# A change to a kernel

A Trainium2 kernel in raw Bass. Each change is traced through the code before it is run; then its result is given, and at the end why.

## The inputs

From the reference program:

~~~python
kernel_name = 'mk_perceiver_d4_seqx_r2_40ef1f'
~~~

The reference program's inputs, by name, type and shape:

~~~text
x: float32 [8, 64, 512]
ctx_1024: float32 [8, 512, 512]
mask_BxSxS2_ff0: float32 [8, 64, 512]
L0_xattn_Wq: float32 [512, 512]
L0_xattn_bq: float32 [512]
L0_xattn_Wk: float32 [512, 512]
L0_xattn_bk: float32 [512]
L0_xattn_Wv: float32 [512, 512]
L0_xattn_bv: float32 [512]
L0_xattn_Wo: float32 [512, 512]
L0_xattn_bo: float32 [512]
L0_attn_w_qkv: float32 [1536, 512]
L0_attn_w_proj: float32 [512, 512]
L0_ffn_ln_scale: float32 [512]
L0_ffn_ln_bias: float32 [512]
L0_ffn_gate_w: float32 [8, 512]
L0_ffn_Wg: float32 [8, 512, 1024]
L0_ffn_Wu: float32 [8, 512, 1024]
L0_ffn_Wd: float32 [8, 1024, 512]
L0_ffn_sWg: float32 [512, 1024]
L0_ffn_sWu: float32 [512, 1024]
L0_ffn_sWd: float32 [1024, 512]
L1_xattn_Wq: float32 [512, 512]
L1_xattn_Wk: float32 [512, 512]
L1_xattn_Wv: float32 [512, 512]
L1_xattn_Wo: float32 [512, 512]
L1_xattn_pre_g: float32 [512]
L1_xattn_pre_b: float32 [512]
L1_xattn_ln_g: float32 [512]
L1_xattn_ln_b: float32 [512]
L1_attn_in_proj_W: float32 [4096, 512]
L1_attn_in_proj_b: float32 [4096]
L1_attn_conv_w: float32 [1024, 4]
L1_attn_conv_b: float32 [1024]
L1_attn_dyn_W: float32 [96, 1024]
L1_attn_dyn_b: float32 [96]
L1_attn_dt_c: float32 [32]
L1_attn_selB_W: float32 [64, 1024]
L1_attn_selC_W: float32 [64, 1024]
L1_attn_seldt_W: float32 [32, 1024]
L1_attn_beta_W: float32 [32, 1024]
L1_attn_beta_b: float32 [32]
L1_attn_rg_W: float32 [32, 1024]
L1_attn_rg_b: float32 [32]
L1_attn_ug_W: float32 [32, 1024]
L1_attn_ug_b: float32 [32]
L1_attn_Q_W: float32 [2048, 1024]
L1_attn_out_W: float32 [512, 1024]
L1_attn_D: float32 [1024]
L1_attn_rms_w: float32 [512]
L1_attn_gn_w: float32 [1024]
L1_attn_gn_b: float32 [1024]
L1_ffn_gate_W: float32 [512, 4]
L1_ffn_gate_b: float32 [4]
L1_ffn_W1: float32 [4, 512, 512]
L1_ffn_b1: float32 [4, 512]
L1_ffn_g1: float32 [4, 512]
L1_ffn_be1: float32 [4, 512]
L1_ffn_W2: float32 [4, 512, 512]
L1_ffn_b2: float32 [4, 512]
L1_ffn_g2: float32 [4, 512]
L1_ffn_be2: float32 [4, 512]
L2_xattn_Wq: float32 [512, 512]
L2_xattn_bq: float32 [512]
L2_xattn_Wk: float32 [512, 512]
L2_xattn_bk: float32 [512]
L2_xattn_Wv: float32 [512, 512]
L2_xattn_bv: float32 [512]
L2_attn_ln1_g: float32 [2, 512]
L2_attn_ln1_b: float32 [2, 512]
L2_attn_wq: float32 [2, 512, 512]
L2_attn_bq: float32 [2, 512]
L2_attn_wk: float32 [2, 512, 512]
L2_attn_bk: float32 [2, 512]
L2_attn_wv: float32 [2, 512, 512]
L2_attn_bv: float32 [2, 512]
L2_attn_wo: float32 [2, 512, 512]
L2_attn_bo: float32 [2, 512]
L2_attn_ln2_g: float32 [2, 512]
L2_attn_ln2_b: float32 [2, 512]
L2_attn_w1: float32 [2, 512, 2048]
L2_attn_b1: float32 [2, 2048]
L2_attn_w2: float32 [2, 2048, 512]
L2_attn_b2: float32 [2, 512]
L2_attn_lnf_g: float32 [512]
L2_attn_lnf_b: float32 [512]
L2_ffn_Wg: float32 [512, 8]
L2_ffn_W1: float32 [8, 512, 2048]
L2_ffn_W2: float32 [8, 2048, 512]
L3_xattn_Wq: float32 [512, 512]
L3_xattn_bq: float32 [512]
L3_xattn_Wk: float32 [512, 512]
L3_xattn_bk: float32 [512]
L3_xattn_Wv: float32 [512, 512]
L3_xattn_bv: float32 [512]
L3_xattn_Wo: float32 [512, 512]
L3_xattn_bo: float32 [512]
L3_attn_Wq: float32 [512, 512]
L3_attn_bq: float32 [512]
L3_attn_Wk: float32 [512, 512]
L3_attn_bk: float32 [512]
L3_attn_Wv: float32 [512, 512]
L3_attn_bv: float32 [512]
L3_attn_Wo: float32 [512, 512]
L3_attn_bo: float32 [512]
L3_attn_W1: float32 [512, 2048]
L3_attn_b1: float32 [2048]
L3_attn_W2: float32 [2048, 512]
L3_attn_b2: float32 [512]
L3_attn_g1: float32 [512]
L3_attn_beta1: float32 [512]
L3_attn_g2: float32 [512]
L3_attn_beta2: float32 [512]
L3_ffn_gate_w: float32 [32, 512]
L3_ffn_gate_b: float32 [32]
L3_ffn_w1: float32 [32, 513, 2048]
L3_ffn_w2: float32 [32, 2049, 512]
~~~

## The kernel

This version passes the check below. Parts that the changes do not touch are left out, as marked.

~~~python
from contextlib import ExitStack, contextmanager
import numpy as np
import concourse.bass as bass
from concourse import mybir
F32 = mybir.dt.float32
ACT = mybir.ActivationFunctionType
ALU = mybir.AluOpType
X = mybir.AxisListType.X
P = 128
B, S, D = 8, 64, 512
N = B * S
T = N // P
C = D // P
SK = 512
KC = SK // P
class Signal:
    times = 1
    def __init__(self, sem):
        self.sem, self.made, self.base = sem, 0, 0
    def up(self, n=1):
        self.made += n * Signal.times
        return self.sem, n
    def at(self, n):
        return self.sem, self.base + n
@contextmanager
def repeat(eng, n):
    with eng.Fori(0, n) as i:
        Signal.times = n
        yield i
        Signal.times = 1
class Chain:
    def __init__(self, eng, steps, i=0, per=0):
        self.eng, self.steps, self.i, self.per = eng, steps, i, per
        self.start = steps.made
        self.n = 0
    def __call__(self, ins):
        ins.then_inc(*self.steps.up())
        self.n += 1
        self.eng.wait_ge(self.steps.sem, self.start + self.n + (self.i * self.per if self.per else 0))
    def end(self):
        assert not self.per or self.n == self.per, (self.n, self.per)
class Machine:
    def __init__(self, nc, ctx, d):
        self.nc, self.ctx, self.d = nc, ctx, d
        self.marks, self.idle = {}, []
        self.count = 0
        self.x = self.sb("x_tokens", [P, T, D])
        self.y = self.sb("normed_tokens", [P, T, D])
        self.yT = self.sb("normed_features", [P, C, N])
        self.ident = self.sb("identity", [P, P])
        self.ones = self.sb("ones_row", [1, P])
        self.minus_half = self.sb("minus_half", [P, T])
        self.stats = self.sb("stats", [P, T, 6])
        self.mv = self.sb("mean_var", [P, T, 2])
        self.den = self.sb("var_eps", [P, T])
        self.rstd = self.sb("rstd", [P, T])
        self.ps = ctx.enter_context(nc.psum_tensor("banks", [P, 8, 512], F32))
    def sb(self, name, shape):
        return self.ctx.enter_context(self.nc.sbuf_tensor(name, shape, F32))
    @contextmanager
    def local(self, **shapes):
        with ExitStack() as s:
            self.count += 1
            yield [s.enter_context(self.nc.sbuf_tensor(f"{n}_{self.count}", sh, F32)) for n, sh in shapes.items()]
    def sig(self, name):
        if name not in self.marks:
            if not self.idle:
                self.count += 1
                self.idle.append(Signal(self.ctx.enter_context(self.nc.semaphore(f"{name}_{self.count}"))))
            s = self.idle.pop()
# ... lines 71 to 76 stand in the diff
    @contextmanager
    def block(self, *credits):
        for s in self.marks.values():
            s.base = s.made
        if credits:
            with self.nc.Block() as b:
                @b.gpsimd
                def _(pool):
                    for signal, n in credits:
                        pool.sem_inc(*signal.up(n))
        with self.nc.Block() as b:
            yield b
def constants(m):
    made, x_landed = m.sig("constants_made"), m.sig("x_landed")
    with m.block() as block:
        @block.gpsimd
        def _(pool):
            step = Chain(pool, made)
            step(pool.memset(m.ident[:], 0.0))
            step(pool.affine_select(out=m.ident[:], in_=m.ident[:], compare_op=ALU.not_equal, fill=1.0,
                                    base=0, pattern=[[-1, P]], channel_multiplier=1))
# ... lines 98 to 100 left out
        def _(sp):
            sp.dma_start(m.x[:], m.d["x"]).then_inc(*x_landed.up(16))
            sp.wait_ge(*x_landed.at(16))
def start_loads(sp, ahead):
    for signal, *pairs in (ahead if isinstance(ahead, list) else [ahead] if ahead else []):
        for dst, src in pairs:
            sp.dma_start(dst, src).then_inc(*signal.up(16))
# ... lines 108 to 112 left out
def normalise(m, dst, src, eps, rms=False, dstT=None, scale=None, bias=None, ahead=None, vectors=None):
    summed, ready, rooted = m.sig("moments_step"), m.sig("variance_ready"), m.sig("rstd_ready")
    normed, turned = m.sig("tile_normed"), m.sig("turned")
    with m.block() as block:
        send(block, ahead)
        landed = (vectors.sem, vectors.made) if vectors else None
        def take(eng, c):
            eng.wait_ge(*turned.at(c + 1))
            if eng is m.nc.scalar:
                m.nc.scalar.activation(dstT[:, c, :], m.ps[:, c, :], ACT.Identity,
                                       bias=0.0 if bias is None else bias[:, c:c + 1],
                                       scale=1.0 if scale is None else scale[:, c:c + 1])
# ... lines 125 to 132 left out
        def _(dve):
# ... lines 134 to 155 left out
            if dstT is not None:
                if landed:
                    dve.wait_ge(*landed)
# ... lines 159 to 164 left out
        if dstT is not None:
            @block.tensor
            def _(pe):
                for c in range(C):
# ... lines 169 to 172 left out
                    ins.then_inc(*turned.up())
            @block.scalar
            def _(act):
                if landed:
                    act.wait_ge(*landed)
                for c in range(0, C, 2):
                    take(act, c)
def linear_features(m, outs, kchunks=C, sent=None, ahead=None, beside=None):
    landed = [m.sig(f"weights_landed_{i}") for i in range(len(outs))]
# ... lines 182 to 184 left out
    with m.block() as block:
        first = (sent.sem, sent.made) if sent else landed[0].at(16)
        @block.sync
        def _(sp):
            for o, (_, w, buf, _, _, _) in enumerate(outs):
                if o or not sent:
                    sp.dma_start(buf[:], w).then_inc(*landed[o].up(16))
            start_loads(sp, ahead)
        @block.tensor
        def _(pe):
            for n, (o, mm) in enumerate(work):
                _, _, buf, srcT, _, _ = outs[o]
                if mm == 0:
                    pe.wait_ge(*(landed[o].at(16) if o else first))
# ... lines 199 to 206 left out
        def take(eng, mine, signal):
            for n, (o, mm) in enumerate(work):
                if on_act[n] != mine:
                    continue
                dstT, _, _, _, bias, f = outs[o]
                eng.wait_ge(*product.at(n + 1))
                if mine:
                    eng.activation(dstT[:, mm, :], m.ps[:, n % 4, :], f,
                                   bias=0.0 if bias is None else bias[:, mm:mm + 1]).then_inc(*signal.up())
# ... lines 216 to 230 left out
def linear_tokens(m, dst, srcT, w, buf, kchunks, brow=None, add=None, sent=None, ahead=None):
    landed, product = m.sig("weights_landed_0"), m.sig("tokens_product")
# ... lines 233 to 271 left out
def cross_attention(m, oT, qT, hd, scale, wkb, wvb, ctxT, kbias=None, vbias=None, mask=None, clip=None, knorm=None,
                    ahead=None):
# ... lines 274 to 276 left out
    R = 4
# ... lines 278 to 284 left out
    turned, turned_taken, attended, o_taken = s("probs_turned"), s("probs_turned_taken"), s("attended"), s("attended_taken")
# ... lines 286 to 289 left out
    with m.local(kT=[P, 2, C, SK], v=[P, 2, KC, D], q2=[P, 2, J, P],
                 pr=[P, R, SK], prT=[P, 2, KC, P], sc=[P, 2, SK], col=[P, 2, J, 4],
                 extra=[P, few, SK], extraT=[P, C if knorm else 1, SK]) as \
            (kT, v, q2, pr, prT, sc, col, extra, extraT), \
            m.block((o_taken, 1), (turned_taken, 2)) as block:
        ps = m.ps
# ... lines 296 to 564 left out
def self_attention(m, oT, qT, kT, v, scale, clip=None, bound=None, custom=False, ahead=None):
    H, hd, R = 16, 32, 4
    s = m.sig
    scored, scores_taken, step_s = s("self_scored"), s("self_scores_taken"), s("self_step")
    centred, powered, inverted, zeroed = s("self_centred"), s("self_exp"), s("self_sum_inverted"), s("self_zeroed")
    probs_ready = s("self_probs_ready")
    turned, turned_taken = s("self_turned"), s("self_turned_taken")
    attended, o_taken = s("self_attended"), s("self_attended_taken")
    with m.local(sc=[P, 3, H, S], bd=[P, 2, H, P], prT=[P, 2, H, P], col=[P, 3, 3, H]) as (sc, bd, prT, col), \
            m.block() as block:
        ps = m.ps
# ... lines 576 to 580 left out
        def _(pe):
# ... lines 582 to 590 left out
            def turn_probs(t):
                pe.wait_ge(*probs_ready.at(t + 1))
                for g in range(R):
# ... lines 594 to 598 left out
                    ins.then_inc(*turned.up())
            def attend(t):
                pe.wait_ge(*turned_taken.at(R * t + R))
                if t >= 1:
                    pe.wait_ge(*o_taken.at(t))
# ... lines 604 to 619 left out
        def _(act):
            def take_scores(t):
# ... lines 622 to 624 left out
                for half in range(2):
                    rows = slice(64 * half, 64 * half + 64)
                    src = ps[rows, 0:R, :].rearrange("p r (c n) -> p r c n", c=R)[:, :, :, 64 * half:64 * half + 64]
                    act.activation(sc[rows, t % 3, :, :].rearrange("p (r c) n -> p r c n", r=R), src, ACT.Copy,
                                   scale=scale).then_inc(*scores_taken.up())
            def power(t):
                act.wait_ge(*centred.at(t + 1))
                act.activation(sc[:, t % 3, :, :], sc[:, t % 3, :, :], ACT.Exp).then_inc(*powered.up())
            def take_turned(t):
                for g in range(R):
                    act.wait_ge(*turned.at(R * t + g + 1))
                    if g == 0 and t >= 2:
                        act.wait_ge(*attended.at(t - 1))
                    act.activation(prT[:, t % 2, R * g:R * g + R, :].rearrange("p g n -> p (g n)"), ps[:, 4 + g % 2, :],
                                   ACT.Copy).then_inc(*turned_taken.up())
# ... lines 640 to 648 left out
        def _(dve):
            step = Chain(dve, step_s)
            def wide(a):
                return a.unsqueeze(2).to_broadcast([P, H, S])
            def rows_of(a):
                return a.unsqueeze(1).to_broadcast([P, H, S])
            def centre(t):
# ... lines 656 to 662 left out
                dve.tensor_tensor(w, w, wide(col[:, t % 3, 0, :]), ALU.subtract).then_inc(*centred.up())
            def finish(t):
                w = sc[:, t % 3, :, :]
                dve.wait_ge(*powered.at(t + 1))
# ... lines 667 to 669 left out
                if custom:
# ... lines 671 to 674 left out
                    dve.reciprocal(col[:, t % 3, 2, :], col[:, t % 3, 1, :]).then_inc(*inverted.up())
                else:
                    dve.reciprocal(col[:, t % 3, 2, :], col[:, t % 3, 1, :]).then_inc(*inverted.up())
                dve.wait_ge(*inverted.at(t + 1))
                if t >= 2:
                    dve.wait_ge(*turned.at(R * t - R))
# ... lines 681 to 691 left out
            def take_output(t):
                dve.wait_ge(*attended.at(t + 1))
                dve.tensor_copy(oT[:, :, t * P:(t + 1) * P],
                                ps[:, 6, :].rearrange("p (c n) -> p c n", c=C)).then_inc(*o_taken.up())
# ... lines 696 to 704 left out
def L0_xattn(m):
    d = m.d
    vectors, out_sent = m.sig("vectors_and_Wq"), m.sig("Wo_sent")
    with m.local(qT=[P, C, N], oT=[P, C, N], w=[P, C, D], bv=[P, D], bo=[P, D], b=[P, 2, C],
                 wkb=[P, C, D], wvb=[P, C, D], ctxT=[P, 2, C, SK]) as (qT, oT, w, bv, bo, b, wkb, wvb, ctxT):
# ... lines 710 to 717 left out
def L0_attn(m):
    d = m.d
    q_sent, v_sent, out_sent = m.sig("Wq_and_masks_sent"), m.sig("Wv_sent"), m.sig("Wo_sent")
    with m.local(qT=[P, C, N], kT=[P, C, N], v=[P, T, D], w=[P, C, D], w2=[P, C, D], w3=[P, C, D],
# ... lines 722 to 724 left out
                            (kT, d["L0_attn_w_k"], w2, m.yT, None, ACT.Identity)], sent=q_sent,
                        ahead=(v_sent, (w3[:], d["L0_attn_w_v"])))
        linear_tokens(m, v, m.yT, None, w3, C, sent=v_sent, ahead=(out_sent, (w[:], d["L0_attn_w_proj"])))
        self_attention(m, m.yT, qT, kT, v, 32 ** -0.5, 100.0, bound[:], custom=True)
        linear_tokens(m, m.x, m.yT, None, w, C, add=m.x, sent=out_sent)
def L3_xattn(m):
    d = m.d
    vectors, out_sent = m.sig("vectors_and_Wq"), m.sig("Wo_sent")
    with m.local(qT=[P, C, N], oT=[P, C, N], w=[P, C, D], bv=[P, D], bo=[P, D], b=[P, 2, C],
                 wkb=[P, C, D], wvb=[P, C, D], ctxT=[P, 2, C, SK]) as (qT, oT, w, bv, bo, b, wkb, wvb, ctxT):
        normalise(m, m.y, m.x, 1e-5, dstT=m.yT, ahead=(
            vectors, (w[:], d["L3_xattn_Wq"]), (b[:, 0, :], d["L3_xattn_bq"]), (b[:, 1, :], d["L3_xattn_bk"]),
            (bv[:], d["L3_xattn_bv"].partition_broadcast(P)), (bo[:], d["L3_xattn_bo"].partition_broadcast(P))))
        linear_features(m, [(qT, None, w, m.yT, b[:, 0, :], ACT.Identity)], sent=vectors,
                        ahead=first_loads(m, wkb, wvb, ctxT, d["L3_xattn_Wk"], d["L3_xattn_Wv"]))
# ... lines 740 to 746 stand in the diff
        @block.tensor
        def _(pe):
# ... lines 749 to 758 stand in the diff
    with m.local(sc=[P, T, E], one=[P, T], cmp=[P, T, E, E], eq=[P, T, E, E], sel=[P, T, E]) as \
            (sc, one, cmp, eq, sel), m.block() as block:
        @block.scalar
        def _(act):
            act.wait_ge(*centred.at(1))
            act.activation(sc[:], sc[:], ACT.Exp).then_inc(*powered.up())
        @block.vector
        def _(dve):
            step = Chain(dve, step_s)
            wide = lambda a: a.unsqueeze(2).to_broadcast([P, T, E])
            step(dve.tensor_copy(sc[:], m.ps[:, 0, 0:T * E].rearrange("p (t e) -> p t e", t=T)))
            step(dve.tensor_reduce(one[:], sc[:], X, ALU.max))
            dve.tensor_tensor(sc[:], sc[:], wide(one[:]), ALU.subtract).then_inc(*centred.up())
            dve.wait_ge(*powered.at(1))
            if normal:
                step(dve.tensor_reduce(one[:], sc[:], X, ALU.add))
                step(dve.reciprocal(one[:], one[:]))
                step(dve.tensor_tensor(sc[:], sc[:], wide(one[:]), ALU.mult))
            for t in range(T):
                mine = sc[:, t, :].unsqueeze(2).to_broadcast([P, E, E])
                other = sc[:, t, :].unsqueeze(1).to_broadcast([P, E, E])
                dve.tensor_tensor(cmp[:, t], other, mine, ALU.is_gt)
                step(dve.tensor_tensor(eq[:, t], other, mine, ALU.is_equal))
                step(dve.tensor_tensor(eq[:, t], eq[:, t], before, ALU.mult))
            step(dve.tensor_tensor(cmp[:], cmp[:], eq[:], ALU.add))
            step(dve.tensor_reduce(sel[:], cmp[:], X, ALU.add))
            step(dve.tensor_scalar(sel[:], sel[:], float(k), None, ALU.is_lt))
            step(dve.tensor_tensor(w[:, :, 0:E], sc[:], sel[:], ALU.mult))
            if renormal:
                step(dve.tensor_reduce(one[:], w[:, :, 0:E], X, ALU.add))
                step(dve.tensor_scalar(one[:], one[:], eps, None, ALU.add))
                step(dve.reciprocal(one[:], one[:]))
                step(dve.tensor_tensor(w[:, :, 0:E], w[:, :, 0:E], wide(one[:]), ALU.mult))
# ... lines 792 to 868 stand in the diff
    vectors, out_sent = m.sig("vectors_and_Wq"), m.sig("Wo_sent")
    with m.local(qT=[P, C, N], oT=[P, C, N], w=[P, C, D], pre=[P, 2, C], ln=[P, 2, C], rows=[P, 2, D],
                 wkb=[P, C, D], wvb=[P, C, D], ctxT=[P, 2, C, SK]) as (qT, oT, w, pre, ln, rows, wkb, wvb, ctxT):
        normalise(m, m.y, m.x, 1e-5, ahead=(
             vectors, (pre[:, 0, :], d["L1_xattn_pre_g"]), (pre[:, 1, :], d["L1_xattn_pre_b"]),
             (ln[:, 0, :], d["L1_xattn_ln_g"]), (ln[:, 1, :], d["L1_xattn_ln_b"]),
             (rows[:, 0, :], d["L1_xattn_ln_g_row"].partition_broadcast(P)),
             (rows[:, 1, :], d["L1_xattn_ln_b_row"].partition_broadcast(P)), (w[:], d["L1_xattn_Wq"])))
        normalise(m, m.y, m.y, 1e-5, dstT=m.yT, scale=pre[:, 0, :], bias=pre[:, 1, :], vectors=vectors)
        linear_features(m, [(qT, None, w, m.yT, None, ACT.Identity)], sent=vectors,
                        ahead=first_loads(m, wkb, wvb, ctxT, d["L1_xattn_Wk"], d["L1_xattn_Wv"]))
        cross_attention(m, oT, qT, 64, 1.0 / temp, wkb, wvb, ctxT,
                        clip=10000.0 * temp, knorm=(pre[:, 0, :], pre[:, 1, :]), ahead=(out_sent, (w[:], d["L1_xattn_Wo"])))
        turn_back(m, m.y, oT)
        normalise(m, m.y, m.y, 1e-5, dstT=m.yT, scale=ln[:, 0, :], bias=ln[:, 1, :])
        product, gelu_done, step_s = m.sig("tokens_product"), m.sig("gelu_done"), m.sig("gelu_step")
        with m.block() as block:
            @block.tensor
            def _(pe):
                pe.wait_ge(out_sent.sem, out_sent.made)
# ... lines 889 to 907 left out
def turn_back(m, dst, srcT):
    turned = m.sig("turned")
    with m.block() as block:
        @block.tensor
        def _(pe):
            for t in range(T):
                for c in range(C):
                    ins = pe.transpose(m.ps[:, t, c * P:(c + 1) * P], srcT[:, c, t * P:(t + 1) * P], m.ident[:])
                ins.then_inc(*turned.up())
        @block.vector
        def _(dve):
            for t in range(T):
                dve.wait_ge(*turned.at(t + 1))
                dve.tensor_copy(dst[:, t, :], m.ps[:, t, :])
def L1_ffn(m):
    d, E = m.d, 4
    s = m.sig
    vectors, first_sent = s("gate_vectors"), s("first_expert_sent")
    w1_landed, w2_landed = s("e1_landed"), s("e2_landed")
    first, second, var_ready, rooted = s("e_first"), s("e_second"), s("e_var"), s("e_rstd")
    hidden, normed, turned, relued, step_s = s("e_hidden_normed"), s("e_normed"), s("e_turned"), s("e_relu"), s("e_step")
    with m.local(w=[P, T, E], gw=[P, C, E], gb=[1, E], before=[P, E, E], w1=[P, C, D], w2=[P, C, D], h=[P, T, D],
# ... lines 930 to 940 left out
        with m.block((normed, 1)) as block:
# ... lines 942 to 955 left out
            def _(pe):
                def products(bank, srcT, weights, bias, signal):
                    for t in range(T):
# ... lines 959 to 961 left out
                        pe.matmul(ps[:, bank + t, :], m.ones[0:1, :], bias, start=False, stop=True)\
                          .then_inc(*signal.up())
                def turn_hidden(e):
                    pe.wait_ge(*hidden.at(e + 1))
                    for c in range(C):
                        for t in range(T):
                            ins = pe.transpose(ps[:, c, t * P:(t + 1) * P], h[:, t, c * P:(c + 1) * P], m.ident[:])
                        ins.then_inc(*turned.up())
                pe.wait_ge(first_sent.sem, first_sent.made)
# ... lines 971 to 985 left out
            def _(act):
                with repeat(act, E) as e:
                    for c in range(C):
                        act.wait_ge(*turned.at(C * e + c + 1))
                        act.activation(hT[:, c, :], ps[:, c, :], ACT.Relu, bias=be1[:, e, c:c + 1],
                                       scale=g1[:, e, c:c + 1]).then_inc(*relued.up())
# ... lines 992 to 1036 left out
def L2_xattn(m):
    d = m.d
    scale = (D / 16) ** 0.5
    s = m.sig
    ctxt_landed, ctx_landed = [s("pair_ctxT_landed0"), s("pair_ctxT_landed1")], [s("pair_ctx_landed0"), s("pair_ctx_landed1")]
    scored, max_ready, powered, scaled = s("pair_scored"), s("pair_max_ready"), s("pair_exp"), s("pair_scaled")
    turned, taken, attended, o_taken, step_s = s("pair_turned"), s("pair_turned_taken"), s("pair_attended"), s("pair_attended_taken"), s("pair_step")
    biased = s("pair_bias_scored")
    with m.local(qT=[P, C, N], q2T=[P, C, N], w=[P, C, D], w2=[P, C, D], b=[P, 2, C], bv=[P, D],
                 ctxT=[P, 2, 2, C, SK], ctx=[P, 2, 2, KC, D]) as (qT, q2T, w, w2, b, bv, ctxT, ctx):
# ... lines 1047 to 1049 left out
        vectors, k_sent = s("vectors_and_Wq"), s("Wk_sent")
# ... lines 1051 to 1057 left out
        with m.local(pr=[P, SK], prT=[P, KC, P], sc=[P, SK],
                     col=[P, T, 4], qb=[P, T]) as (pr, prT, sc, col, qb), m.block() as block:
# ... lines 1060 to 1135 left out
    with m.local(wa=[P, C, FF], wb=[P, FF // P, D], cols2=[P, 2, C], b1c=[P, FF // P], b2r=[P, D]) as \
            (wa, wb, cols2, b1c, b2r):
        with m.local(qT=[P, C, N], kT=[P, C, N], v=[P, T, D], wqo=[P, C, D], wkk=[P, C, D], cols=[P, 6, C],
                     bvr=[P, D], bor=[P, D], bound=[P, S], trig=[P, 2, S], perm=[P, P]) as \
# ... lines 1140 to 1156 left out
        with m.local(h=[P, FF // P, N]) as (h,):
# ... lines 1158 to 1161 left out
    turned, sin_s, cos_s = m.sig("pairs_turned"), m.sig("sin_multiplied"), m.sig("cos_multiplied")
    with m.local(tmp=[P, 2 * C, N]) as (tmp,), m.block() as block:
# ... lines 1164 to 1188 left out
    with m.local(n=[P, T, D]) as (n,):
# ... lines 1190 to 1194 left out
        with m.local(rows=[P, 2, D]) as (rows,):
# ... lines 1196 to 1210 left out
    with m.local(n=[P, T, D]) as (n,):
# ... lines 1212 to 1215 left out
    d, E, F, CAP = m.d, 8, 2048, S // 8
    SL = B * CAP
    s = m.sig
    vectors = s("switch_vectors")
    w1_landed = [[s(f"switch_w1_landed{odd}{i}") for i in range(4)] for odd in range(2)]
    w2_landed = [s(f"switch_w2_landed{i}") for i in range(4)]
    with m.local(xT=[P, C, E + 1, SL], cmbT=[P, E, N], wa=[P, 2, 4, C, 512], wb=[P, 4, 4, D]) as (xT, cmbT, wa, wb):
        with m.local(w=[P, T, E], gw=[P, C, E], before=[P, E, E], earlier=[P, P], place=[P, CAP], one=[P, T, E],
                     disp=[P, T, E, SL], hot=[P, T * E, CAP]) as (w, gw, before, earlier, place, one, disp, hot):
# ... lines 1225 to 1297 left out
        up_done, gelu_done, turned, mine_ready = s("switch_up"), s("switch_gelu"), s("switch_turned"), s("switch_mine_ready")
        taken = [s("switch_turned_taken_dve"), s("switch_turned_taken_act")]
        down_done, o_taken, combined, cleared = s("switch_down"), s("switch_o_taken"), s("switch_combined"), s("switch_cleared")
        HALF = 64
        with m.local(mine=[P, 2, C, SL], cm=[P, 2, N], hq=[P, 2, 512], hT=[P, 2, 512], o=[P, 2, D]) as \
# ... lines 1303 to 1394 left out
    d, E, F = m.d, 32, 2048
    FC = F // P
# ... lines 1397 to 1399 left out
    vectors = s("last_vectors")
    with m.local(kept=[E, B, S], mT=[P, C, E + 1, B], oT=[P, C, B, E], b1c=[P, E, FC], b2c=[P, E, C],
                 wa=[P, 2, Q, F], wb=[P, 2, Q, Q, D], fold=[P, B], gw=[P, C, E], gb=[E, 1]) as \
# ... lines 1403 to 1410 left out
        scored, centred, powered, step_s = s("gate_scored"), s("route_centred"), s("route_exp"), s("route_step")
        kept_ready, k_turned, kt_taken, merged, merged_taken = s("kept_ready"), s("kept_turned"), s("kept_turned_taken"), s("merged"), s("merged_taken")
        with m.local(sc=[E, B, S], left=[E, B, S], top=[E, B, 8], one=[E, B], keptT=[P, T, E]) as \
# ... lines 1414 to 1476 left out
        up_done, down_done, h_copied, h_turned = s("last_up"), s("last_down"), s("last_h_copied"), s("last_h_turned")
        biased, h_ready, parts_copied, summed, o_taken = s("last_biased"), s("last_h_ready"), s("last_parts_copied"), s("last_summed"), s("last_o_taken")
        mine_ready, zeroed = s("last_mine_ready"), s("last_zeroed")
        with m.local(hq=[P, 512], pre=[P, FC, B], h=[P, FC, B4], part=[P, D],
                     mine=[P, 2, C, B4]) as (hq, pre, h, part, mine):
# ... lines 1482 to 1560 left out
        with m.local(o=[E, B, D]) as (o,), m.block() as block:
# ... lines 1562 to 1589 left out
    with m.local(pairs=[P, 6, NC, N], va=[P, NC, N], u=[P, NC, N], W=[P, NC, 512], vecs=[P, 8, NC], convw=[P, NC, 4],
                 inb=[P, 4 * NC], rmsw=[P, C]) as (pairs, va, u, W, vecs, convw, inb, rmsw):
        key = pairs[:, 4:6]
        flat = lambda a: a.rearrange("p c n -> p (c n)")
        weights = [flat(a).rearrange("p (k n) -> p k n", k=C) for a in (W[:], pairs[:, 2], pairs[:, 3])]
        out_sent = s("out_weights_sent")
        vectors, k_sent, small_sent = s("vectors_and_V"), s("K0_sent"), s("small_sent")
# ... lines 1597 to 1612 left out
        with m.local(quantT=[P, 2, N], qw=[P, 2, NC, P], mean=[P, P]) as (quantT, qw, mean):
# ... lines 1614 to 1619 left out
        linear_tokens(m, m.x, va, None, W, NC, m.y, m.x, sent=out_sent)
def convolution(m, u, v, w, vecs):
    NC = 8
    done, step_s = m.sig("convolved"), m.sig("conv_step")
    def convolve(dve):
        step = Chain(dve, step_s)
# ... lines 1626 to 1641 left out
class SmallParts:
    def __init__(self, pairs, W):
        H, NC = 32, 8
        NS = 11 * H
        self.weights = W[:].rearrange("p c n -> p (c n)")[:, 0:NC * NS].rearrange("p (c n) -> p c n", c=NC)
# ... lines 1647 to 1834 left out
def L1_scan(m, pairs, q, u, qw):
    NC = 8
# ... lines 1837 to 1841 left out
    UNROLL = 7
# ... lines 1843 to 1929 left out
def L1_gate_and_norm(m, y, u, z, squares, zw, mean, z_landed, vecs, inb, ahead):
    NC, CB = 8, 8 * B
# ... lines 1932 to 2016 left out
def _lay_out(inputs):
# ... lines 2018 to 2087 left out
    NC, H = 8, 32
# ... lines 2089 to 2138 left out
~~~

## The check

Each version is built for the chip and then run in the instruction-level simulator with its race detector on. The run must end, and the outputs must be finite and agree with the reference within bounds. A version can fail by a data race, a semaphore race, a deadlock, NaN or inf, wrong values, a read of memory that it has not written, or a refusal by the build. The simulator fills memory that was never written with NaN and refuses most reads of bytes that still belong to an earlier tile.

## Change 1, to the kernel above

~~~diff
--- before.py
+++ after.py
@@ -71,6 +71,9 @@
             s.base = s.made
             self.marks[name] = s
         return self.marks[name]
+    def fresh(self, name):
+        self.count += 1
+        return Signal(self.ctx.enter_context(self.nc.semaphore(f"{name}_{self.count}")))
     def stage_done(self):
         self.idle += self.marks.values()
         self.marks = {}
@@ -740,7 +743,7 @@
         cross_attention(m, oT, qT, 32, 32 ** -0.5, wkb, wvb, ctxT, b[:, 1, :], bv[:],
                         ahead=(out_sent, (w[:], d["L3_xattn_Wo"])))
         linear_tokens(m, m.x, oT, None, w, C, bo[:], m.x, sent=out_sent)
-def gate_scores(m, weights, srcT, E, brow=None, sent=None, ahead=None):
+def gate_scores(m, weights, srcT, E, brow=None, sent=None, ahead=None, bank=0):
     scored = m.sig("gate_scored")
     with m.block() as block:
         send(block, ahead)
@@ -749,10 +752,10 @@
             pe.wait_ge(sent.sem, sent.made)
             for t in range(T):
                 for c in range(C):
-                    ins = pe.matmul(m.ps[:, 0, t * E:(t + 1) * E], srcT[:, c, t * P:(t + 1) * P], weights[:, c, :],
+                    ins = pe.matmul(m.ps[:, bank, t * E:(t + 1) * E], srcT[:, c, t * P:(t + 1) * P], weights[:, c, :],
                                     start=(c == 0), stop=(c == C - 1 and brow is None))
                 if brow is not None:
-                    ins = pe.matmul(m.ps[:, 0, t * E:(t + 1) * E], m.ones[0:1, :], brow, start=False, stop=True)
+                    ins = pe.matmul(m.ps[:, bank, t * E:(t + 1) * E], m.ones[0:1, :], brow, start=False, stop=True)
             ins.then_inc(*scored.up())
 def route(m, w, E, k, before, normal, eps=0.0, renormal=True):
     step_s, centred, powered = m.sig("route_step"), m.sig("route_centred"), m.sig("route_exp")
@@ -792,77 +795,324 @@
 def L0_ffn(m):
     d, E, F = m.d, 8, 1024
     FC = F // P
+    H = 64
+    SLOTS = 2 * N // H + E - 1
+    PAIRS = (SLOTS + 1) // 2
+    MORE = SLOTS - E
+    UNIT = C * F
+    R = 8
+    SHARED_AFTER = 3
     s = m.sig
-    vectors, up_landed, down_landed = s("gate_vectors"), s("gated_up_landed"), s("gated_down_landed")
-    with m.local(w=[P, T, E + 1], wg=[P, C, F], wu=[P, C, F], wd=[P, FC, D]) as (w, wg, wu, wd):
-        with m.local(z=[P, T, D], zT=[P, C, N], ln=[P, 2, C], gw=[P, C, E], before=[P, E, E]) as \
-                (z, zT, ln, gw, before):
-            normalise(m, m.y, m.x, 1e-5, dstT=m.yT, ahead=(
-                vectors, (ln[:, 0, :], d["L0_ffn_ln_scale"]), (ln[:, 1, :], d["L0_ffn_ln_bias"]),
-                (gw[:], d["L0_ffn_gate_w"]), (before[:], d["before8"].partition_broadcast(P))))
-            normalise(m, z, m.y, 1e-5, dstT=zT, scale=ln[:, 0, :], bias=ln[:, 1, :], vectors=vectors,
-                      ahead=(up_landed, (wg[:], d["L0_ffn_Wg"][0]), (wu[:], d["L0_ffn_Wu"][0])))
-            gate_scores(m, gw, zT, E, sent=vectors, ahead=(down_landed, (wd[:], d["L0_ffn_Wd"][0])))
-            route(m, w, E, 2, before[:], True, 1e-5)
-        up_done, silu_done, h_ready = s("gated_up_product"), s("gated_silu"), s("gated_h_ready")
-        down_done, added, one_set = s("gated_down_product"), s("gated_added"), s("shared_gate_set")
-        with m.local(sg=[P, 2, N], h=[P, FC, N]) as (sg, h), m.block((h_ready, 1), (added, T)) as block:
+    units, freed = [], []
+    def in_order(*group):
+        units.extend(group)
+        freed.extend([len(units)] * len(group))
+    in_order(("Wg", E), ("Wu", E))
+    for p in range(PAIRS):
+        for name in ("Wg", "Wu", "Wd"):
+            in_order(*[(name, ("slot", slot)) for slot in (2 * p, 2 * p + 1) if slot < SLOTS])
+        if p == SHARED_AFTER:
+            in_order(("Wd", E))
+    where = {key: u for u, key in enumerate(units)}
+    vectors = s("gate_vectors")
+    landed = [s(f"unit_landed{r}") for r in range(R)]
+    rows_x = m.nc.dram_tensor("slot_inputs", (PAIRS * P, D), F32, kind="Internal").ap()
+    rows_y = m.nc.dram_tensor("slot_outputs", (PAIRS * P, D), F32, kind="Internal").ap()
+    with m.local(ring=[P, R, UNIT], gw=[P, C, E], before=[P, E, E], place=[P, E]) as (ring, gw, before, place):
+        def up_unit(u):
+            return ring[:, u % R, :].rearrange("p (k f) -> p k f", k=C)
+        def down_unit(u):
+            return ring[:, u % R, :].rearrange("p (k f) -> p k f", k=FC)
+        def into_ring(u):
+            return up_unit(u) if units[u][0] != "Wd" else down_unit(u)
+        def static_source(u):
+            name, key = units[u]
+            return d[f"L0_ffn_{name}"][key if key == E else key[1]]
+        with m.local(z=[P, T, D], zT=[P, C, N], ln=[P, 2, C]) as (z, zT, ln):
+            normalise(m, m.y, m.x, 1e-5, dstT=m.yT, ahead=[
+                (vectors, (ln[:, 0, :], d["L0_ffn_ln_scale"]), (ln[:, 1, :], d["L0_ffn_ln_bias"]),
+                 (gw[:], d["L0_ffn_gate_w"]), (before[:], d["before8"].partition_broadcast(P)),
+                 (place[:], d["place"].partition_broadcast(P))),
+                *[(landed[u], (into_ring(u), static_source(u))) for u in range(R)]])
+            normalise(m, z, m.y, 1e-5, dstT=zT, scale=ln[:, 0, :], bias=ln[:, 1, :], vectors=vectors)
+            gate_scores(m, gw, zT, E, sent=vectors, bank=6)
+        made, centred, powered, step_s = s("sort_constants"), s("route_centred"), s("route_exp"), s("route_step")
+        chosen, ranked, placed, ids_ready = s("chosen"), s("ranked"), s("placed"), s("slot_ids_ready")
+        filled, scattered, stored = m.fresh("slots_filled"), m.fresh("scattered"), [m.fresh(f"slot_stored{i}") for i in range(2)]
+        x_landed, x_turned, x_taken = [m.fresh(f"slot_x_landed{i}") for i in range(2)], s("slot_x_turned"), s("slot_x_taken")
+        read = s("unit_read")
+        up_done, silu_done, hs_ready = s("shared_up"), s("shared_silu"), s("shared_h_ready")
+        shared_done, shared_added = s("shared_down"), s("shared_added")
+        gate_done, lift_done, gate_silu, h_ready = s("slot_gate"), s("slot_lift"), s("slot_silu"), s("slot_h_ready")
+        turned, act_took, dve_took = s("slot_h_turned"), s("slot_hT_act"), s("slot_hT_dve")
+        down_done, o_taken, back = s("slot_down"), s("slot_o_taken"), [m.fresh(f"rows_back{t}") for t in range(T)]
+        with m.local(hs=[P, FC, N], xt=[P, 2, D], xT=[P, 2, C, P], sg=[P, 2, 512], h=[P, F], hT=[P, FC, P], o=[P, 2, D],
+                     w=[P, T, E], sc=[P, T, E], sel=[P, T, E], pos=[P, T, E], tmp=[P, T, E], one=[P, T],
+                     cmp=[P, T, E, E], eq=[P, T, E, E], tri=[P, P], full=[P, P], nb=[P, 5, E], least=[P, 2, T],
+                     share=[P, 2, T], marks=[1, 2 * E], idf=[1, 2 * E]) as \
+                (hs, xt, xT, sg, h, hT, o, w, sc, sel, pos, tmp, one, cmp, eq, tri, full, nb, least, share, marks, idf), \
+                m.nc.sbuf_tensor("slot_of_token", [P, 2, T], mybir.dt.uint32) as where_to, \
+                m.nc.sbuf_tensor("expert_of_slot", [1, 2 * E], mybir.dt.int32) as ids, \
+                m.block() as block:
             ps = m.ps
             @block.sync
             def _(sp):
-                with repeat(sp, E) as e:
-                    sp.wait_ge(*h_ready.at(1 + FC * e + FC))
-                    sp.dma_start(wg[:], d["L0_ffn_Wg"][e + 1]).then_inc(*up_landed.up(16))
-                    sp.dma_start(wu[:], d["L0_ffn_Wu"][e + 1]).then_inc(*up_landed.up(16))
-                    sp.wait_ge(*added.at(T + T * e + T))
-                    sp.dma_start(wd[:], d["L0_ffn_Wd"][e + 1]).then_inc(*down_landed.up(16))
+                for u in range(R, len(units)):
+                    name, key = units[u]
+                    sp.wait_ge(*read.at(freed[u - R]))
+                    if key != E and key[1] >= E:
+                        if u == where[("Wg", ("slot", E))]:
+                            sp.wait_ge(*ids_ready.at(1))
+                        i = key[1] - E
+                        expert = sp.value_load(ids[0:1, i:i + 1], min_val=0, max_val=E)
+                        source = d[f"L0_ffn_{name}"][bass.ds(expert, 1)].rearrange("o p k f -> p (o k) f")
+                    else:
+                        source = static_source(u)
+                    sp.dma_start(into_ring(u), source).then_inc(*landed[u % R].up(16))
             @block.gpsimd
             def _(pool):
-                pool.memset(w[:, :, E:E + 1], 1.0).then_inc(*one_set.up())
+                step = Chain(pool, made)
+                pool.memset(h[:], 0.0)
+                pool.memset(tri[:], 1.0)
+                step(pool.memset(full[:], 1.0))
+                step(pool.affine_select(out=tri[:], in_=tri[:], compare_op=ALU.is_gt, fill=0.0,
+                                        base=0, pattern=[[1, P]], channel_multiplier=-1))
+                for p in range(PAIRS):
+                    pool.dma_start(rows_x[p * P:(p + 1) * P, :], h[:, 0:D]).then_inc(*filled.up(16))
+                pool.wait_ge(*filled.at(16 * PAIRS))
+                pool.wait_ge(*placed.at(1))
+                for i in range(2):
+                    for t in range(T):
+                        pool.indirect_dma_start(
+                            out=rows_x, out_offset=bass.IndirectOffsetOnAxis(ap=where_to[:, i, t:t + 1], axis=0),
+                            in_=m.y[:, t, :], in_offset=None).then_inc(*scattered.up(16))
+                pool.wait_ge(*scattered.at(32 * T))
+                def load(p):
+                    pool.dma_start(xt[:, p % 2, :], rows_x[p * P:(p + 1) * P, :]).then_inc(*x_landed[p % 2].up(16))
+                load(0)
+                load(1)
+                for p in range(PAIRS):
+                    if p + 2 < PAIRS:
+                        pool.wait_ge(*x_turned.at(p + 1))
+                        load(p + 2)
+                    pool.wait_ge(*o_taken.at(p + 1))
+                    pool.dma_start(rows_y[p * P:(p + 1) * P, :], o[:, p % 2, :]).then_inc(*stored[p % 2].up(16))
+                for i in range(2):
+                    pool.wait_ge(*stored[i].at(16 * (PAIRS // 2)))
+                for t in range(T):
+                    for i in range(2):
+                        pool.indirect_dma_start(
+                            out=hs[:, 2 * t + i, :], out_offset=None, in_=rows_y,
+                            in_offset=bass.IndirectOffsetOnAxis(ap=where_to[:, i, t:t + 1], axis=0))\
+                            .then_inc(*back[t].up(16))
             @block.tensor
             def _(pe):
-                with repeat(pe, E + 1) as e:
-                    pe.wait_ge(*up_landed.at(32 * e))
-                    for n in range(FC):
-                        if n >= 2:
-                            pe.wait_ge(*h_ready.at(FC * e + n))
-                        for half, wb in ((0, wg), (1, wu)):
+                def await_unit(u):
+                    pe.wait_ge(*landed[u % R].at(16 * (u // R)))
+                def rank():
+                    pe.wait_ge(*chosen.at(1))
+                    pe.wait_ge(*made.at(2))
+                    for t in range(T):
+                        for before_t in range(t):
+                            pe.matmul(ps[:, 5, t * E:(t + 1) * E], full[:], sel[:, before_t, :],
+                                      start=(before_t == 0), stop=False)
+                        pe.matmul(ps[:, 5, t * E:(t + 1) * E], tri[:], sel[:, t, :], start=(t == 0), stop=True)
+                    for t in range(T):
+                        ins = pe.matmul(ps[:, 5, T * E:(T + 1) * E], full[:], sel[:, t, :],
+                                        start=(t == 0), stop=(t == T - 1))
+                    ins.then_inc(*ranked.up())
+                def turn_x(p):
+                    pe.wait_ge(*x_landed[p % 2].at(16 * (p // 2 + 1)))
+                    if p:
+                        pe.wait_ge(*x_taken.at(p))
+                    for c in range(C):
+                        ins = pe.transpose(ps[:, 7, c * P:(c + 1) * P], xt[:, p % 2, c * P:(c + 1) * P], m.ident[:])
+                    ins.then_inc(*x_turned.up())
+                await_unit(0)
+                await_unit(1)
+                for n in range(FC):
+                    if n >= 2:
+                        pe.wait_ge(*hs_ready.at(n - 1))
+                    for half, wb in ((0, up_unit(0)), (1, up_unit(1))):
+                        for k in range(C):
+                            ins = pe.matmul(ps[:, 2 * half + n % 2, :], wb[:, k, n * P:(n + 1) * P], m.yT[:, k, :],
+                                            start=(k == 0), stop=(k == C - 1))
+                    ins.then_inc(*up_done.up())
+                    if n == 1:
+                        rank()
+                pe.wait_ge(*hs_ready.at(FC))
+                pe.sem_inc(*read.up(2))
+                turn_x(0)
+                for p in range(PAIRS):
+                    sides = [slot for slot in (2 * p, 2 * p + 1) if slot < SLOTS]
+                    pe.wait_ge(*x_taken.at(p + 1))
+                    for kind, (name, signal) in enumerate((("Wg", gate_done), ("Wu", lift_done))):
+                        for slot in sides:
+                            await_unit(where[(name, ("slot", slot))])
+                        for half in range(2):
+                            if p == SHARED_AFTER + 1:
+                                pe.wait_ge(*shared_added.at(2 * kind + half + 1))
                             for k in range(C):
-                                ins = pe.matmul(ps[:, 2 * half + n % 2, :], wb[:, k, n * P:(n + 1) * P],
-                                                m.yT[:, k, :], start=(k == 0), stop=(k == C - 1))
-                        ins.then_inc(*up_done.up())
-                    pe.wait_ge(*down_landed.at(16 * e))
-                    for t in range(T):
-                        pe.wait_ge(*added.at(T * e + t + 1))
-                        for k in range(FC):
-                            if t == 0 and k >= FC - 2:
-                                pe.wait_ge(*h_ready.at(1 + FC * e + k + 1))
-                            ins = pe.matmul(ps[:, 4 + t, :], h[:, k, t * P:(t + 1) * P], wd[:, k, :],
+                                for side, slot in enumerate(sides):
+                                    wb = up_unit(where[(name, ("slot", slot))])
+                                    ins = pe.matmul(ps[H * side:H * side + H, 2 * kind + half, :],
+                                                    xT[:, p % 2, k, H * side:H * side + H],
+                                                    wb[:, k, 512 * half:512 * half + 512],
+                                                    start=(k == 0), stop=(k == C - 1))
+                            ins.then_inc(*signal.up())
+                        pe.wait_ge(*signal.at(2 * p + 2))
+                        pe.sem_inc(*read.up(len(sides)))
+                    if p + 1 < PAIRS:
+                        turn_x(p + 1)
+                    for half in range(2):
+                        pe.wait_ge(*h_ready.at(2 * p + half + 1))
+                        for i in range(4):
+                            c = 4 * half + i
+                            ins = pe.transpose(ps[:, 4 + half, i * P:(i + 1) * P], h[:, c * P:(c + 1) * P], m.ident[:])
+                        ins.then_inc(*turned.up())
+                    for slot in sides:
+                        await_unit(where[("Wd", ("slot", slot))])
+                    if p:
+                        pe.wait_ge(*o_taken.at(p))
+                    for k in range(FC):
+                        if k % 4 == 0:
+                            pe.wait_ge(*(dve_took if k else act_took).at(p + 1))
+                        for side, slot in enumerate(sides):
+                            ins = pe.matmul(ps[H * side:H * side + H, 6, :], hT[:, k, H * side:H * side + H],
+                                            down_unit(where[("Wd", ("slot", slot))])[:, k, :],
                                             start=(k == 0), stop=(k == FC - 1))
-                        ins.then_inc(*down_done.up())
+                    ins.then_inc(*down_done.up())
+                    pe.wait_ge(*down_done.at(p + 1))
+                    pe.sem_inc(*read.up(len(sides)))
+                    if p == SHARED_AFTER:
+                        u = where[("Wd", E)]
+                        await_unit(u)
+                        for t in range(T):
+                            for k in range(FC):
+                                ins = pe.matmul(ps[:, t, :], hs[:, k, t * P:(t + 1) * P], down_unit(u)[:, k, :],
+                                                start=(k == 0), stop=(k == FC - 1))
+                            ins.then_inc(*shared_done.up())
+                        pe.wait_ge(*shared_done.at(T))
+                        pe.sem_inc(*read.up())
             @block.scalar
             def _(act):
-                with repeat(act, E + 1) as e:
-                    for n in range(FC):
-                        act.wait_ge(*up_done.at(FC * e + n + 1))
-                        if n >= 2:
-                            act.wait_ge(*h_ready.at(FC * e + n))
-                        else:
-                            act.wait_ge(*h_ready.at(1 + FC * e))
-                        act.activation(sg[:, n % 2, :], ps[:, n % 2, :], ACT.Silu).then_inc(*silu_done.up())
+                act.wait_ge(*centred.at(1))
+                act.activation(sc[:], sc[:], ACT.Exp).then_inc(*powered.up())
+                for n in range(FC):
+                    act.wait_ge(*up_done.at(n + 1))
+                    if n >= 2:
+                        act.wait_ge(*hs_ready.at(n - 1))
+                    act.activation(sg[:, n % 2, :], ps[:, n % 2, :], ACT.Silu).then_inc(*silu_done.up())
+                def take_x(p):
+                    act.wait_ge(*x_turned.at(p + 1))
+                    act.activation(xT[:, p % 2, :, :], ps[:, 7, :].rearrange("p (c n) -> p c n", c=C), ACT.Copy)\
+                       .then_inc(*x_taken.up())
+                act.wait_ge(*hs_ready.at(FC))
+                take_x(0)
+                for p in range(PAIRS):
+                    for half in range(2):
+                        act.wait_ge(*gate_done.at(2 * p + half + 1))
+                        act.activation(sg[:, half, :], ps[:, half, :], ACT.Silu).then_inc(*gate_silu.up())
+                    if p + 1 < PAIRS:
+                        take_x(p + 1)
+                    act.wait_ge(*turned.at(2 * p + 1))
+                    act.activation(hT[:, 0:4, :], ps[:, 4, :].rearrange("p (c n) -> p c n", c=4), ACT.Copy)\
+                       .then_inc(*act_took.up())
+                    act.wait_ge(*down_done.at(p + 1))
+                    if p >= 2:
+                        act.wait_ge(*stored[p % 2].at(16 * (p // 2)))
+                    act.activation(o[:, p % 2, :], ps[:, 6, :], ACT.Copy).then_inc(*o_taken.up())
             @block.vector
             def _(dve):
-                dve.wait_ge(*one_set.at(1))
-                with repeat(dve, E + 1) as e:
-                    for n in range(FC):
-                        dve.wait_ge(*silu_done.at(FC * e + n + 1))
-                        dve.tensor_tensor(h[:, n, :], ps[:, 2 + n % 2, :], sg[:, n % 2, :], ALU.mult)\
+                step = Chain(dve, step_s)
+                wide = lambda a: a.unsqueeze(2).to_broadcast([P, T, E])
+                each = lambda a: a.unsqueeze(1).to_broadcast([P, T, E])
+                def shared_h(n):
+                    dve.wait_ge(*silu_done.at(n + 1))
+                    dve.tensor_tensor(hs[:, n, :], ps[:, 2 + n % 2, :], sg[:, n % 2, :], ALU.mult).then_inc(*hs_ready.up())
+                step(dve.tensor_copy(sc[:], ps[:, 6, 0:T * E].rearrange("p (t e) -> p t e", t=T)))
+                step(dve.tensor_reduce(one[:], sc[:], X, ALU.max))
+                dve.tensor_tensor(sc[:], sc[:], wide(one[:]), ALU.subtract).then_inc(*centred.up())
+                dve.wait_ge(*powered.at(1))
+                step(dve.tensor_reduce(one[:], sc[:], X, ALU.add))
+                step(dve.reciprocal(one[:], one[:]))
+                step(dve.tensor_tensor(sc[:], sc[:], wide(one[:]), ALU.mult))
+                for t in range(T):
+                    mine = sc[:, t, :].unsqueeze(2).to_broadcast([P, E, E])
+                    other = sc[:, t, :].unsqueeze(1).to_broadcast([P, E, E])
+                    dve.tensor_tensor(cmp[:, t], other, mine, ALU.is_gt)
+                    ins = dve.tensor_tensor(eq[:, t], other, mine, ALU.is_equal)
+                step(ins)
+                step(dve.tensor_tensor(eq[:].rearrange("p t e f -> p t (e f)"), eq[:].rearrange("p t e f -> p t (e f)"),
+                                       before[:].rearrange("p e f -> p (e f)").unsqueeze(1).to_broadcast([P, T, E * E]),
+                                       ALU.mult))
+                step(dve.tensor_tensor(cmp[:], cmp[:], eq[:], ALU.add))
+                step(dve.tensor_reduce(sel[:], cmp[:], X, ALU.add))
+                dve.tensor_scalar(sel[:], sel[:], 2.0, None, ALU.is_lt).then_inc(*chosen.up())
+                dve.wait_ge(*chosen.at(1))
+                step(dve.tensor_tensor(w[:], sc[:], sel[:], ALU.mult))
+                step(dve.tensor_reduce(one[:], w[:], X, ALU.add))
+                step(dve.tensor_scalar(one[:], one[:], 1e-5, None, ALU.add))
+                step(dve.reciprocal(one[:], one[:]))
+                step(dve.tensor_tensor(w[:], w[:], wide(one[:]), ALU.mult))
+                dve.tensor_scalar(nb[:, 3, :], place[:], -float(H), float(H * (E - 1)), ALU.mult, ALU.add)
+                dve.tensor_copy(marks[0:1, 0:E], place[0:1, :])
+                dve.tensor_scalar(marks[0:1, E:2 * E], place[0:1, :], float(E), None, ALU.add)
+                step(dve.tensor_scalar(nb[:, 4, :], place[:], float(H), None, ALU.mult))
+                shared_h(0)
+                shared_h(1)
+                dve.wait_ge(*ranked.at(1))
+                counts, ranks = ps[:, 5, T * E:(T + 1) * E], ps[:, 5, 0:T * E].rearrange("p (t e) -> p t e", t=T)
+                step(dve.tensor_tensor(cmp[:, 0], counts.unsqueeze(2).to_broadcast([P, E, E]),
+                                       nb[:, 4, :].unsqueeze(1).to_broadcast([P, E, E]), ALU.is_gt))
+                step(dve.tensor_reduce(nb[:, 0, :], cmp[:, 0], X, ALU.add))
+                step(dve.tensor_scalar(nb[:, 0, :], nb[:, 0, :], -1.0, 0.0, ALU.add, ALU.max))
+                step(dve.tensor_tensor(cmp[:, 0], nb[:, 0, :].unsqueeze(1).to_broadcast([P, E, E]), before[:], ALU.mult))
+                step(dve.tensor_reduce(nb[:, 1, :], cmp[:, 0], X, ALU.add))
+                step(dve.scalar_tensor_tensor(nb[:, 2, :], nb[:, 1, :], float(H), nb[:, 3, :], ALU.mult, ALU.add))
+                dve.tensor_tensor(pos[:], ranks, each(nb[:, 4, :]), ALU.add)
+                step(dve.scalar_tensor_tensor(tmp[:], ranks, H - 0.5, each(nb[:, 2, :]), ALU.is_gt, ALU.mult))
+                step(dve.tensor_tensor(pos[:], pos[:], tmp[:], ALU.add))
+                dve.scalar_tensor_tensor(tmp[:], sel[:], -4096.0, pos[:], ALU.mult, ALU.add)
+                step(dve.tensor_tensor(pos[:], pos[:], sel[:], ALU.mult))
+                dve.tensor_reduce(least[:, 0, :], tmp[:], X, ALU.min)
+                step(dve.tensor_reduce(least[:, 1, :], pos[:], X, ALU.max))
+                dve.tensor_scalar(where_to[:, 0, :], least[:, 0, :], 4096.0, None, ALU.add)
+                dve.tensor_copy(where_to[:, 1, :], least[:, 1, :]).then_inc(*placed.up())
+                shared_h(2)
+                step(dve.tensor_tensor(nb[:, 1, :], nb[:, 1, :], nb[:, 0, :], ALU.add))
+                sorted_by = cmp[0:1, 0:2].rearrange("p a b c -> p (a b) c")
+                step(dve.tensor_tensor(sorted_by, nb[0:1, 1, :].unsqueeze(1).to_broadcast([1, 2 * E, E]),
+                                       marks[:].unsqueeze(2).to_broadcast([1, 2 * E, E]), ALU.is_le))
+                step(dve.tensor_reduce(idf[:], sorted_by, X, ALU.add))
+                dve.tensor_copy(ids[:], idf[:]).then_inc(*ids_ready.up())
+                dve.tensor_tensor(tmp[:], tmp[:], wide(least[:, 0, :]), ALU.is_equal)
+                step(dve.tensor_tensor(pos[:], pos[:], wide(least[:, 1, :]), ALU.is_equal))
+                dve.tensor_tensor(tmp[:], tmp[:], w[:], ALU.mult)
+                step(dve.tensor_tensor(pos[:], pos[:], w[:], ALU.mult))
+                dve.tensor_reduce(share[:, 0, :], tmp[:], X, ALU.add)
+                step(dve.tensor_reduce(share[:, 1, :], pos[:], X, ALU.add))
+                for n in range(3, FC):
+                    shared_h(n)
+                dve.wait_ge(*filled.at(16 * PAIRS))
+                for p in range(PAIRS):
+                    for half in range(2):
+                        dve.wait_ge(*gate_silu.at(2 * p + half + 1))
+                        dve.wait_ge(*lift_done.at(2 * p + half + 1))
+                        dve.tensor_tensor(h[:, 512 * half:512 * half + 512], ps[:, 2 + half, :], sg[:, half, :], ALU.mult)\
                            .then_inc(*h_ready.up())
+                    dve.wait_ge(*turned.at(2 * p + 2))
+                    dve.tensor_copy(hT[:, 4:8, :], ps[:, 5, :].rearrange("p (c n) -> p c n", c=4)).then_inc(*dve_took.up())
+                    if p == SHARED_AFTER:
+                        for t in range(T):
+                            dve.wait_ge(*shared_done.at(t + 1))
+                            dve.tensor_tensor(m.x[:, t, :], ps[:, t, :], m.x[:, t, :], ALU.add).then_inc(*shared_added.up())
+                for i in range(2):
                     for t in range(T):
-                        dve.wait_ge(*down_done.at(T * e + t + 1))
-                        dve.wait_ge(*added.at(T * e + t + 1))
-                        dve.scalar_tensor_tensor(m.x[:, t, :], ps[:, 4 + t, :], w[:, t, bass.ds(e, 1)], m.x[:, t, :],
-                                                 ALU.mult, ALU.add).then_inc(*added.up())
+                        dve.wait_ge(*back[t].at(32))
+                        ins = dve.scalar_tensor_tensor(m.x[:, t, :], hs[:, 2 * t + i, :], share[:, i, t:t + 1], m.x[:, t, :],
+                                                       ALU.mult, ALU.add)
+                    step(ins)
 def L1_xattn(m):
     d = m.d
     temp = float(D) ** 0.5
~~~

### Trace

**Step 1. The hunks in order.**
- `fresh`: a new semaphore outside `marks`, with base 0.
- `gate_scores`: a `bank` argument, default 0.
- `L0_ffn`: the dense loop over 9 experts becomes sorted slots. H=64, SLOTS=16+7=23, PAIRS=12, UNIT=4096 floats, and an 8-deep `ring` with `landed`/`read`. Two DRAM tensors `rows_x` and `rows_y` are added, with indirect scatter and gather. PSUM banks are 0-3 (up, gate, lift, shared down), 4-5 (h transposes), 5 (ranks), 6 (scores, down) and 7 (x transposes).

**Step 2. Space.** `x`, `y`, `yT` and the small persistent tiles take 25,776 bytes. `ring` is 131,072, plus 416 for `gw`, `before` and `place`. The block tiles are `hs` 16,384, six 4,096-byte tiles and about 4.2 KB of small ones, about 45.1 KB. The total is about 202.4 KB against about 208 KiB, so it fits with roughly 10 KB spare.

**Step 3. Ring order and counts.** Units are 0,1 = shared Wg,Wu; 2-7 pair 0; 8-13 pair 1; 14-19; 20-25; 26 = shared Wd; 27 = Wg of slot 8. The first block loads u=0..7, all static, and each `landed[u]` has then counted 16 more. `m.block` sets base to that count, so `await_unit(0)` waits base+0 and `await_unit(8)` waits base+16. `freed` is 2,2,4,4,6,6,8,8..., and PE adds 2 after `hs_ready.at(FC)`, then `len(sides)` per group in the same order, with one for unit 26 after pair 3. The last pair has one side in both lists. Could the refill of unit 8 overwrite unit 0 too early? SP waits `read.at(2)`, and PE increments only after `hs_ready.at(8)`, which follows every shared up matmul. Later increments follow `wait_ge(*signal.at(2 * p + 2))`, `down_done.at(p + 1)` or, for unit 26, `shared_done.at(T)`, so a sequencer increment cannot outrun a matmul.

**Step 4. Dynamic experts.** The first dynamic unit is u=27, exactly where `ids_ready.at(1)` is waited. `i` runs 0..14 within 16 ids. The id counts experts whose inclusive end is at most i, so 0..8; 8 selects the shared weights for an unused slot, inside the 9 entries. The rearrange `o p k f -> p (o k) f` gives the ring shape. This makes 45 `value_load` calls on SP; whether register use is bounded is not in the printed lines, so nothing is claimed.

**Step 5. Ranking.** `affine_select` keeps `i - p > 0`, so `tri[k,i]` is 1 for k<i and its matmul counts earlier tokens in the tile; `full` adds earlier tiles. At t=0 `tri` starts the group; at t=1 `full` starts and `tri` adds. Does a later start in bank 5 harm an earlier group? The Trainium skill's PSUM page says `first_mm` clears bits, not data, and the earlier groups are already closed. PE waits `chosen.at(1)` and `made.at(2)`.

**Step 6. Positions.** Rank r<64 gives 64e+r. Otherwise nb2 = 64·base + 448 − 64e, giving 64(8+base)+(r−64), the right row of an extra slot. Can slots overflow? The sum of max(1, ceil(c/64)) with sum 1024 is at most 23, so rows are below 1472 of 1536. `tmp` is pos−4096 for the two chosen, and its minimum is the lower row; `pos*sel` has the upper row as its maximum, always above 0. The two differ, so each of the 1024 destinations is unique. `share` selects the same entries by equality before multiplying by `w`. `before` is used as f<e, as in `route`. The contents of `d["place"]` stand in left-out lines; the arithmetic needs 0..7, in line with its use for CAP=8.

**Step 7. DVE dependences.** `dve.tensor_tensor(pos[:], ranks, ...)` has no increment, but the next instruction is stepped before `pos` is read; the queue is strict FIFO, and the later completion is waited. The same holds for `tmp`, `least`, `nb[:, 3, :]` and the `cmp`/`eq` pair. `where_to` half 0 precedes the half that raises `placed`. No vector instruction takes two PSUM tensors: `ranks`, `counts` and banks 2/3 are always paired with SBUF.

**Step 8. DRAM traffic.** Twelve fills reach 192; the pool waits 192 before scattering, and DVE waits 192 before writing `h`. Eight scatters reach 128, and `scattered.at(32 * T)` = 128 precedes `load(0)`. The scatters overlap in time on `rows_x`: is that a write race? By step 6 the rows are disjoint, so there is no shared byte. `m.y` equals the source of `yT`, so experts see the old input. `stored[i].at(96)` matches six stores per parity before the gathers, and each `back[t]` needs the full 32.

**Step 9. First phase, possible deadlock.** ACT first waits `centred`, which DVE raises before waiting `powered`. PE does n=0,1, then `rank()` waits `chosen`; DVE reaches it without PE. DVE then needs `silu_done` 1,2, available from n=0,1, and then `ranked`. PE n=2 waits `hs_ready.at(1)`, and n=3 waits 2. All progress. Gate scores in bank 6 are not touched by banks 0-3 or 5.

**Step 10. Slot pairs.**
- Pair 0: `x_taken.at(1)`, then gate into banks 0,1 and lift into 2,3. Side 0 writes partitions 0-63 and side 1 64-127. Both open groups in one bank, but the quadrants are different, and the same PSUM page calls those independent.
- Pair p's transposes wait `h_ready` 2p+1 and 2p+2, which also free banks 0-3 and `sg` for pair p+1.
- DVE rewrites `h` only after `turned.at(2 * p + 2)` of the previous pair.
- ACT rewrites `hT[:, 0:4]` after `turned`, itself issued after PE waited the previous `down_done`.
- Bank 7 is protected by `x_taken.at(p)`, and bank 6 by `o_taken.at(p)`. `o` at p=2 waits `stored[0].at(16)`.
- `xt[0]` is reloaded for pair 2 after `x_turned.at(1)`.

**Step 11. Shared down.** After pair 3 PE writes banks 0-3; their readers ended at `h_ready.at(8)`. Pair 4 waits `shared_added` 1,2,3,4 for banks 0,1,2,3. DVE does its `hT` copy before waiting `shared_done`, so there is no cycle. `hs` is then reused by the gathers, after `o_taken.at(12)`, which follows all PE work.

**Step 12. Last pair.** p=11 has slot 22 only. Banks 0-3 and 6 keep pair 10's upper halves, so ACT and DVE read finite, written values. `rows_x` rows 1472-1535 were zero-filled, and the spare `rows_y` rows are never gathered. `turn_x(12)` is not issued, and the pool stops loading at p=9 with pair 11.

**Step 13. Weighing.** No traced line leaves a hazard open. The riskiest accesses are the overlapping indirect scatters and the gathers from `rows_y`, closed by `scattered.at(32 * T)`, `stored[i].at(16 * (PAIRS // 2))` and unique rows. What remains is unseen: `place`, and the builder's register use for 45 loads. The forecast is that the version passes.

Verdict before the run: it passes the check (chance of passing: 70 in 100).

### Result

The version passed the check.

## Why change 1 passed

A near version failed with a data race:

~~~text
RaceCondition: Single-core race (core 0)
WRITE(place_46) without proper synchronization with prior op READ(place_46) which is DVE instruction #544, but this WRITE is only synchronized with DVE instructions through #541.
Prior Instruction I-4907 : DVE TensorScalarPtr out=[dt.float32@marks_58_set+8:[[16, 1], [1, 8]]] in=[dt.float32@place_46_set:[[8, 1], [1, 8]], 8] op0=AluOpType.add reverse0=False op1=AluOpType.bypass reverse1=False apply_transpose=False is_tensor_scalar_addr=False is_scalar_tensor_tensor=False is_tensor_tensor_scan=False negate_second_output=False 
[cut]
~~~

From that version to this one (the hunks that bear on the fault; 2 others are left out):

~~~diff
--- before.py
+++ after.py
@@ -850,5 +849,5 @@
         with m.local(hs=[P, FC, N], xt=[P, 2, D], xT=[P, 2, C, P], sg=[P, 2, 512], h=[P, F], hT=[P, FC, P], o=[P, 2, D],
                      w=[P, T, E], sc=[P, T, E], sel=[P, T, E], pos=[P, T, E], tmp=[P, T, E], one=[P, T],
-                     cmp=[P, T, E, E], eq=[P, T, E, E], tri=[P, P], full=[P, P], nb=[P, 4, E], least=[P, 2, T],
+                     cmp=[P, T, E, E], eq=[P, T, E, E], tri=[P, P], full=[P, P], nb=[P, 5, E], least=[P, 2, T],
                      share=[P, 2, T], marks=[1, 2 * E], idf=[1, 2 * E]) as \
                 (hs, xt, xT, sg, h, hT, o, w, sc, sel, pos, tmp, one, cmp, eq, tri, full, nb, least, share, marks, idf), \
@@ -1061,5 +1059,5 @@
                 dve.tensor_copy(marks[0:1, 0:E], place[0:1, :])
                 dve.tensor_scalar(marks[0:1, E:2 * E], place[0:1, :], float(E), None, ALU.add)
-                step(dve.tensor_scalar(place[:], place[:], float(H), None, ALU.mult))
+                step(dve.tensor_scalar(nb[:, 4, :], place[:], float(H), None, ALU.mult))
                 shared_h(0)
                 shared_h(1)
@@ -1067,5 +1065,5 @@
                 counts, ranks = ps[:, 5, T * E:(T + 1) * E], ps[:, 5, 0:T * E].rearrange("p (t e) -> p t e", t=T)
                 step(dve.tensor_tensor(cmp[:, 0], counts.unsqueeze(2).to_broadcast([P, E, E]),
-                                       place[:].unsqueeze(1).to_broadcast([P, E, E]), ALU.is_gt))
+                                       nb[:, 4, :].unsqueeze(1).to_broadcast([P, E, E]), ALU.is_gt))
                 step(dve.tensor_reduce(nb[:, 0, :], cmp[:, 0], X, ALU.add))
                 step(dve.tensor_scalar(nb[:, 0, :], nb[:, 0, :], -1.0, 0.0, ALU.add, ALU.max))
@@ -1073,5 +1071,5 @@
                 step(dve.tensor_reduce(nb[:, 1, :], cmp[:, 0], X, ALU.add))
                 step(dve.scalar_tensor_tensor(nb[:, 2, :], nb[:, 1, :], float(H), nb[:, 3, :], ALU.mult, ALU.add))
-                dve.tensor_tensor(pos[:], ranks, each(place[:]), ALU.add)
+                dve.tensor_tensor(pos[:], ranks, each(nb[:, 4, :]), ALU.add)
                 step(dve.scalar_tensor_tensor(tmp[:], ranks, H - 0.5, each(nb[:, 2, :]), ALU.is_gt, ALU.mult))
                 step(dve.tensor_tensor(pos[:], pos[:], tmp[:], ALU.add))
~~~

The easiest place to break is the run of vector instructions that reads `place` with no wait between them. Three read it: the one that writes `nb[:, 3, :]`, `dve.tensor_copy(marks[0:1, 0:E], place[0:1, :])` and `dve.tensor_scalar(marks[0:1, E:2 * E], ...)`. None carries an increment. The passing version follows with `step(dve.tensor_scalar(nb[:, 4, :], place[:], float(H), None, ALU.mult))`. It only reads `place` and writes a row of `nb` that the three do not touch, so no write needs ordering against those reads. Its `step` then waits before `nb[:, 4, :]` is used in the count comparison and in `pos`.

The near version wrote `step(dve.tensor_scalar(place[:], place[:], ...))`. The message names a WRITE of `place_46` against the READ by DVE #544, whose output is `marks_58` at +8, the second half of `marks`. The write was synchronized only through #541, likely the last stepped weight multiply. A `step` waits after its own instruction, so it cannot order that write after the reads before it. The message shows that the detector can refuse an in-place write with no wait covering earlier reads, even on the same engine. It does not refuse every such pair: in the passing version `dve.scalar_tensor_tensor(tmp[:], sel[:], -4096.0, pos[:], ALU.mult, ALU.add)` reads `pos`, and `step(dve.tensor_tensor(pos[:], pos[:], sel[:], ALU.mult))` overwrites it next with no wait between. The printed lines do not say why that pair is accepted. The fifth row of `nb` makes room for the separate product, and both readers of the scaled values now use it.

On a chip. No chip run of this version is shown, and a pass in the simulator leaves that open.

The trace in hindsight. The forecast was right. Step 7 comes nearest to the deciding place: it checks vector instructions without increments, but asks only whether their results are waited for before use (`pos`, `tmp`, `least`, `cmp`/`eq`). It never asks whether a tile read by such an instruction is overwritten next, and neither `place` nor the overwrite of `pos` right after the unstepped read that makes `tmp` is examined there. Step 13 puts the main risk in the scatters and gathers; the near run shows one beside `place`. The 202,400-byte total, 23 slots, 72 units, and counts 192, 128 and 96 recount correctly. Steps 6 and 13 rest on left-out lines for the contents of `place`, and steps 4 and 13 leave register use for 45 loads open. The pass settles that the build accepts them and that the values suit the checked inputs.

To carry over. When vector instructions without increments read a small constant tile, check whether the next instruction writes that tile in place: a chain step that waits only after its own instruction does not order its write behind those reads.
